# A change to a kernel

A Trainium2 kernel in raw Bass for eight cores. Each change is traced through the code before it is run; then its result is given, and at the end why.

## The inputs

The reference program's inputs, by name, type and shape, before any split over the cores:

~~~text
L0_attn_hidden_states: float32 [4, 2048, 4096]
L0_attn_Wq: float32 [4096, 4096]
L0_attn_Wk: float32 [4096, 1024]
L0_attn_Wv: float32 [4096, 1024]
L0_attn_Wo: float32 [4096, 4096]
L0_ffn_gate_qweight: int32 [4096, 1376]
L0_ffn_gate_scales: float32 [32, 11008]
L0_ffn_gate_qzeros: int32 [32, 1376]
L0_ffn_up_qweight: int32 [4096, 1376]
L0_ffn_up_scales: float32 [32, 11008]
L0_ffn_up_qzeros: int32 [32, 1376]
L0_ffn_down_qweight: int32 [11008, 512]
L0_ffn_down_scales: float32 [86, 4096]
L0_ffn_down_qzeros: int32 [86, 512]
~~~

## The kernel

This version passes the check below. Parts that the changes do not touch are left out, as marked.

~~~python
import numpy as np
from contextlib import ExitStack
import concourse.bass as bass
import concourse.mybir as mybir
from concourse.bass_utils import run_bass_kernel_spmd
F32 = mybir.dt.float32
BF16 = mybir.dt.bfloat16
I32 = mybir.dt.int32
I16 = mybir.dt.int16
ALU = mybir.AluOpType
AF = mybir.ActivationFunctionType
AX = mybir.AxisListType
# ... lines 13 to 22 left out
GROUPS = ([("V", 0, False), ("K", 0, False), ("K", 1, False), ("V", 1, False),
           ("K", 0, True), ("V", 0, True)] + [("Q", c, True) for c in range(4)]
          + [("K", 1, True), ("V", 1, True)] + [("Q", c, True) for c in range(4, 8)])
SLAB_OF = [2, 0, 1, 3, 0, 2, 4, 5, 6, 7, 1, 3, 8, 9, 10, 11]
TILES = ([(g, t) for t0 in (0, 4) for g in (0, 1) for t in range(t0, t0 + 4)]
         + [(g, t) for g in range(2, len(GROUPS)) for t in range(8)])
NT = len(TILES)
RING = 13
TILES += [(g, t) for g in range(len(GROUPS), len(GROUPS) + 8) for t in range(8)]
K_LIST = [i for i in range(NT) if GROUPS[TILES[i][0]][0] == "K"]
V_LIST = [i for i in range(NT) if GROUPS[TILES[i][0]][0] == "V"]
Q_LIST = [i for i in range(NT) if GROUPS[TILES[i][0]][0] == "Q"]
E_LIST = [i for i in range(NT) if GROUPS[TILES[i][0]][0] != "V"]
KT_LIST = [i for i in K_LIST if GROUPS[TILES[i][0]][2] or TILES[i][1] == 7]
KN = {i: n for n, i in enumerate(K_LIST)}
VN = {i: n for n, i in enumerate(V_LIST)}
QN = {i: n for n, i in enumerate(Q_LIST)}
EN = {i: n for n, i in enumerate(E_LIST)}
KTN = {i: n for n, i in enumerate(KT_LIST)}
BN = {i: n + 1 for n, i in enumerate(i for i in range(NT) if i not in QN)}
NB = len(BN)
ST_SLOT = {i: 15 + n if n < 8 else i + 1 for n, i in enumerate(V_LIST[:16])}
NG = len(GROUPS) + 8
NLY = 11
GU = ([(f, h) for h in range(2) for f in range(2)]
# ... lines 48 to 63 left out
HP = [(0, 8), (8, 16), (16, 24), (24, 32), (32, 35), (35, 40), (40, 48), (48, 51), (51, 56), (56, 64),
      (64, 72), (72, 80), (80, 86)]
def ring_use(n):
    return n // RING + (1 if n % RING >= 8 else 0)
# ... lines 68 to 73 left out
def build_program():
    nc = bass.Bass("TRN2", target_bir_lowering=False)
    es = ExitStack()
    def din(name, shape, dty):
        return nc.dram_tensor(name, shape, dty, kind="ExternalInput").ap()
    def dint(name, shape, dty):
        return nc.dram_tensor(name, shape, dty, kind="Internal").ap()
# ... lines 81 to 96 left out
    out = nc.dram_tensor("out", [M, 4096], F32, kind="ExternalOutput").ap()
    e_sp = dint("e_sp", [2, 2, 8, 512], F32)
    o_sp = dint("o_sp", [7, 2, 128, 4, 512], BF16)
# ... lines 100 to 107 left out
    oT = [sb("oT0", [128, 8, 4, 512], BF16, XT), sb("oT1", [128, 8, 4, 512], BF16, XT + 32768)]
# ... lines 109 to 120 left out
    ring = [sb(f"ring{i}", [128, 4, 512], BF16, RG + 4096 * i) for i in range(RING)]
    ly = ([sb(f"ly{i}", [128, 512], F32, R2 + 58368 + 2048 * i) for i in range(3)]
          + [sb(f"ly{i}", [128, 512], F32, WW + 23808 + 2048 * (i - 3)) for i in range(3, 5)]
          + [sb(f"ly{i}", [128, 512], F32, RG + 40960 + 2048 * (i - 5)) for i in range(5, NLY)])
# ... lines 125 to 127 left out
    koT = sb("koT", [128, 4, 1024], BF16, R2)
    skT = sb("skT", [128, 4, 1088], BF16, R2 + 8192)
    vv = sb("vv", [128, 8, 512], BF16, R2 + 16896)
    eG = sb("eG", [128, 8, 512], BF16, R2 + 25088)
    ko = sb("ko", [128, 8, 512], BF16, R2 + 33280)
    qT = [sb(f"qT{i}", [128, 512], BF16, R2 + 41472 + 1024 * i) for i in range(3)]
    sqT = [sb(f"sqT{i}", [128, 512], BF16, R2 + 44544 + 1024 * i) for i in range(2)]
# ... lines 135 to 150 left out
    ident = sb("ident", [128, 128], BF16, WW)
# ... lines 152 to 157 left out
    skTh = sb("skTh", [128, 8, 64], BF16, WW + 3840)
# ... lines 159 to 161 left out
    sqr = [sb(f"sqr{i}", [128, 512], BF16, WW + 11520 + 1024 * i) for i in range(2)]
    qtr = [sb(f"qtr{i}", [128, 512], BF16, WW + 13568 + 1024 * i) for i in range(2)]
# ... lines 164 to 166 left out
    xr = [sb(f"xr{i}", [128, 512], F32, WW + 6912 + 2048 * i) for i in range(2)]
    junk = [sb(f"junk{i}", [128, 512], BF16, WW + 11520 + 1024 * i) for i in range(4)]
    junk2 = [sb(f"junk2{i}", [128, 512], BF16, WW + 19712 + 1024 * i) for i in range(4)]
    Y = [sb(f"Y{i}", [128, 512], F32, WW + 15616 + 2048 * i) for i in range(4)]
# ... lines 171 to 173 left out
    dss = [sb(f"dss{i}", [128, 7, 128], BF16, WW + 19712 + 1792 * i) for i in range(2)]
    X1 = ([sb(f"X1{i}", [128, 512], F32, WW + 15616 + 2048 * i) for i in range(2)]
          + [sb(f"X1{i}", [128, 512], F32, WW + 23808 + 2048 * (i - 2)) for i in range(2, 4)])
    st = sb("st", [128, 2, 8, 8], F32, WW + 27904)
    lnp = [sb(f"lnp{i}", [128, 8, 7], F32, WW + 3072 + 256 * i) for i in range(2)]
# ... lines 179 to 202 stand in the diff
    d_c, d_cb = sem("d_c"), sem("d_cb")
    d_xp = [sem(f"d_xp{i}") for i in range(8)]
    d_xq = [sem(f"d_xq{i}") for i in range(4)]
    d_xm1 = [sem(f"d_xm1{i}") for i in range(8)]
    d_ring = [sem(f"d_ring{i}") for i in range(RING)]
    d_elst, d_el = sem("d_elst"), [sem(f"d_el{i}") for i in range(4)]
    d_ost = [sem("d_ost0"), sem("d_ost1")]
    d_oT = [sem("d_oT0"), sem("d_oT1")]
    d_xr = [sem("d_xr0"), sem("d_xr1")]
    d_yst = [sem(f"d_yst{i}") for i in range(4)]
# ... lines 213 to 219 stand in the diff
    d_out0, d_out1 = sem("d_out0"), sem("d_out1")
    def hb_at(k0, k1):
        b, at = (0, 0) if k0 < 35 else ((1, 35) if k0 < 51 else (2, 51))
        return hb[b][:, k0 - at:k1 - at, :]
    def kind(i):
        return GROUPS[TILES[i][0]][0] if 0 <= i < NT else None
    def main(i):
        return GROUPS[TILES[i][0]][2]
    def col(i):
# ... lines 229 to 234 stand in the diff
            return el[:, 0, kv // 4, kv % 4, 7:8]
        return el[:, 1, kv // 4, kv % 4, tok(i) - 1:tok(i)]
    def pe_program(t):
        def gsum(i):
            t.wait_ge(dv_bank, BN[i])
            if i >= 8:
                t.wait_ge(ac_G, KN[i])
                nq = sum(1 for q in Q_LIST if q < i)
                if nq:
                    t.wait_ge(dv_snm, nq)
            t.matmul(bank(i if i < 8 else 3), Uc[:], ga[i % 2][:], start=True, stop=True).then_inc(pe_G, 1)
        def dense_mm(i, c, b):
            g, tt = TILES[i]
            w_ = ring[(8 * g + c) % RING] if g else first_w[c]
            for j in range(4 * c, 4 * c + 4):
                if i >= NT:
                    x = oT[tt // 4][:, c, tt % 4, (j % 4) * 128:(j % 4 + 1) * 128]
                else:
                    x = (xt if main(i) else xp)[tt // 4][:, j, (tt % 4) * 128:(tt % 4 + 1) * 128]
                mm = t.matmul(bank(b), x, w_[:, j % 4, :], start=(j == 0), stop=(j == 31))
            return mm
        def dense(i):
            g, tt = TILES[i]
# ... lines 258 to 264 stand in the diff
                t.wait_ge(dv_bank, BN[i - 2])
            for c in range(8):
                if tt == 0:
                    n = 8 * g + c
                    t.wait_ge(d_ring[n % RING], 16 * ring_use(n))
                if i == 32:
                    t.wait_ge(d_xp[c], 32)
                elif i == 36:
                    t.wait_ge(d_xm1[c], 32)
                if i in (NT, NT + 4) and c == 0:
                    t.wait_ge(d_oT[tt // 4], 112)
                if NT <= i < NT + 8 and c == 7:
                    t.wait_ge(ac_O, 57 + tt)
                mm = dense_mm(i, c, i % 2)
                if i >= 8 * NG - 4 and c % 2 == 0:
                    row_quarter(4 * (i - 8 * NG + 4) + c // 2)
                if c == 7:
# ... lines 282 to 306 stand in the diff
            t.wait_ge(ac_G, 4)
            t.wait_ge(dv_bank, BN[i])
            if n:
                t.wait_ge(dv_Tp, n)
            v_ = vh[:, n // 8, :] if tt == 7 else vr[n if n < 8 else n % 2][:]
            for h in range(4):
# ... lines 313 to 342 stand in the diff
                              skT[:, col(i) % 4, tt * 128:tt * 128 + 192], start=True, stop=True)
# ... lines 344 to 349 stand in the diff
                mm = t.matmul(ps[:, 5, h * 128:(h + 1) * 128], Pm[n % 2][:, h, 128:256], ident[:],
                              start=False, stop=True, skip_group_check=True)
            mm.then_inc(pe_PB, 1)
            for h in range(4):
                mm = t.matmul(ps[:, 6, h * 64:(h + 1) * 64], Pm[n % 2][:, h, 0:128], ident[:, 0:64],
                              start=True, stop=True)
            if tt < 7:
                if n // 8 * 7 + tt:
                    t.wait_ge(dv_T, n // 8 * 7 + tt)
                mm = t.matmul(ps[:, 4, 384:512], ko[:, tt, kv * 128:(kv + 1) * 128],
                              vv[:, tt, kv * 128:(kv + 1) * 128], start=True, stop=True)
            mm.then_inc(pe_VB, 1)
        def outputs(i):
            n, tt, kv = QN[i], tok(i), col(i) % 4
            t.wait_ge(dv_PT, n + 1)
            t.wait_ge(ac_PTp, n + 1)
            t.matmul(bank(7), vv[:, tt, kv * 128:(kv + 1) * 128], PT[n % 2][:], start=True, stop=True)
            vp = vh[:, col(i) // 4, :] if tt == 0 else vv[:, tt - 1, :]
            t.matmul(bank(7).rearrange("p (h q) -> p h q", h=4)[:, :, 0:64],
                     vp[:, kv * 128:(kv + 1) * 128], PTp[n % 2][:],
                     start=False, stop=True, skip_group_check=True)
            t.matmul(bank(7), Sb[n % 2][:], qT[n % 3][:], start=False, stop=True,
                     skip_group_check=True).then_inc(pe_O, 1)
        def post(i):
            if kind(i - 4) == "Q":
                outputs(i - 4)
            if kind(i - 3) == "Q":
# ... lines 377 to 392 stand in the diff
                t.wait_ge(dv_row, r + 1)
                t.wait_ge(ac_row, r + 1)
            if r:
                t.wait_ge(ac_te if q % 2 else dv_te, (n - 4) // 2 + 1)
            tb = ps[:, 4 + q, :].bitcast(BF16)
            for j in range(8):
                mm = t.transpose(tb[:, j * 128:(j + 1) * 128],
                                 xrow[r % 4][:].rearrange("t a b -> t (a b)")
                                 .rearrange("t (p j) -> t j p", j=32)[:, 8 * q + j, :], ident[:])
            mm.then_inc(pe_x1, 1)
        for c in range(8):
            t.wait_ge(d_xp[c], 16)
            t.wait_ge(d_xm1[c], 16)
            for i in range(8):
                if i == 4:
                    t.wait_ge(d_ring[(8 + c) % RING], 16)
                mm = dense_mm(i, c, i)
                if c == 7:
                    mm.then_inc(pe_dense, 1)
        for c in range(8):
            if c % 2 == 0:
                t.wait_ge(d_xq[c // 2], 16)
            for i in range(8, 12):
                if c == 0:
                    t.wait_ge(dv_bank, BN[i - 8])
                mm = dense_mm(i, c, i - 8)
                if c == 7:
                    mm.then_inc(pe_dense, 1)
            if c % 2 == 1:
                t.wait_ge(d_c, 48)
                gsum(4 + c // 2)
# ... lines 424 to 431 stand in the diff
            b = 2 * ((u + 1) % 4)
            t.wait_ge(dv_ws, f + 1)
            if u < 3:
                t.wait_ge(dv_te, (8, 15, 16)[u])
                t.wait_ge(ac_te, (8, 15, 16)[u])
            elif u == 3:
                t.wait_ge(dv_bank, NB + 64)
            for mat in range(2):
# ... lines 440 to 444 left out
                for kt in range(32):
                    if u == 0 and kt % 4 == 2:
                        row_quarter(16 + 8 * mat + kt // 4)
                    mm = t.matmul(bank(b + mat), ws[f % 4][:, mat * 33 + kt, :], x1T[half][:, kt, :],
                                  start=(kt == 0), stop=(kt == 31))
                mm.then_inc(pe_gu, 1)
        def down_mm(G, tt, c, kt):
            return t.matmul(bank(down_bank(G, tt)), hb_at(kt, kt + 1)[:, 0, tt * 128:(tt + 1) * 128],
                            wd[(11 * G + c) % 4][:, :, kt - CH[c][0], :], start=(kt == 0), stop=(kt == NF - 1))
        for G in range(16):
            for c, (k0, k1) in enumerate(CH):
                q = 11 * G + c
                if G == 15 and c >= 8:
                    continue
                t.wait_ge(d_wd[q % 4], 16 * (q // 4 + 1))
                for kt in range(k0, k1):
# ... lines 461 to 467 stand in the diff
                        elif kt == 0:
                            t.wait_ge(dv_y2, 4 * (G - 2) + tt + 1)
                        mm = down_mm(G, tt, c, kt)
                        if kt == NF - 1:
                            mm.then_inc(pe_dn, 1)
                        elif kt == k1 - 1 and tt == 3:
                            mm.then_inc(pe_wd, 1)
        for tt in range(4):
            for c in range(8, 11):
# ... lines 477 to 479 left out
                for kt in range(*CH[c]):
                    mm = down_mm(15, tt, c, kt)
            mm.then_inc(pe_dn, 1)
    def dve_program(v):
        step = Count()
        def heads(b):
            return bank(b).rearrange("p (h d) -> p h d", h=4)
        def stat_of(what, i):
            return stat[:, what, i % 2, :]
        def negmax(i):
            v.wait_ge(pe_dense, i + 1)
            return v.tensor_reduce(out=stat_of(0, i), in_=heads(bank_of(i)), axis=AX.X, op=ALU.max, negate=True)
        def rope_products(i):
            Ab, Bb = (A_m, B_m) if main(i) else (A_p, B_p)
            tt = tok(i) if main(i) else 8
            src = heads(bank_of(i))
            cs = cos[:, tt, :].unsqueeze(1).broadcast_to([128, 8, 64])
            sn = sin[:, tt, :].unsqueeze(1).broadcast_to([128, 4, 64])
            dst = Bb[:].rearrange("p (h d) -> p h d", h=4)
            v.wait_ge(d_c, 48)
            v.tensor_tensor(out=Ab[:].rearrange("p (e d) -> p e d", e=8),
                            in0=bank(bank_of(i)).rearrange("p (e d) -> p e d", e=8), in1=cs, op=ALU.mult)
            v.scalar_tensor_tensor(out=dst[:, :, 0:64], in0=src[:, :, 64:128], scalar=-1.0, in1=sn,
                                   op0=ALU.mult, op1=ALU.mult)
            return v.tensor_tensor(out=dst[:, :, 64:128], in0=src[:, :, 0:64], in1=sn, op=ALU.mult)
        def rope_sum(i):
            Ab, Bb = (A_m, B_m) if main(i) else (A_p, B_p)
            return v.tensor_tensor(out=sqr[i % 2][:], in0=Ab[:], in1=Bb[:], op=ALU.add)
        def k_front(i):
            if i not in KTN:
                negmax(i).then_inc(dv_nm, 1)
                return
            negmax(i)
            if KTN[i]:
                v.wait_ge(dv_sk, KTN[i])
            rope_products(i).then_inc(dv_nm, 1)
        def k_gate(i):
# ... lines 517 to 523 stand in the diff
            v.scalar_tensor_tensor(out=ga[i % 2][:], in0=bank(bank_of(i)), scalar=0.0, in1=ga[i % 2][:],
                                   op0=ALU.min, op1=ALU.subtract).then_inc(dv_bank, 1)
        def k_norm(i):
            n = KN[i]
            v.wait_ge(ac_e, EN[i] + 1)
            v.reciprocal(out=stat_of(2, i), in_=stat_of(1, i)).then_inc(dv_step, 1)
# ... lines 530 to 532 left out
            dst = ko if main(i) else ko_p
            if 8 <= n < 16:
                v.wait_ge(pe_D, n - 7)
            for h in range(4):
                s = slice(h * 128, (h + 1) * 128)
                ins = v.scalar_tensor_tensor(out=dst[:, tok(i), s], in0=ek[i % 2][:, s],
# ... lines 539 to 558 stand in the diff
        def v_evac(i):
            n, tt = VN[i], tok(i)
            v.wait_ge(pe_dense, i + 1)
            if main(i):
                if n == 24:
                    v.wait_ge(pe_O, 32)
                dst = vv[:, tt, :]
            elif tt == 7:
                dst = vh[:, n // 8, :]
            else:
                if n >= 8:
                    v.wait_ge(pe_D, n - 1)
                dst = vr[n if n < 8 else n % 2][:]
            v.tensor_scalar(out=dst, in0=bank(bank_of(i)), scalar1=0.5, scalar2=0.0,
                            op0=ALU.mult, op1=ALU.add).then_inc(dv_bank, 1)
        def pre_state(i):
            n, tt, kc = VN[i], tok(i), VN[i] // 8
            v.wait_ge(pe_D, n + 1)
            if tt == 0:
                v.tensor_copy(out=Ts[:, kc * 4:kc * 4 + 4, :], in_=heads(6)).then_inc(dv_Tp, 1)
                return
            v.wait_ge(d_el[kc], 16 * tt)
            v.wait_ge(dv_Tp, n)
            for h in range(4):
                ins = v.scalar_tensor_tensor(out=Ts[:, kc * 4 + h, :], in0=Ts[:, kc * 4 + h, :],
                                             scalar=el[:, 0, kc, h, tt - 1:tt],
                                             in1=ps[:, 6, h * 128:(h + 1) * 128],
                                             op0=ALU.mult, op1=ALU.add)
            ins.then_inc(dv_Tp, 1)
        def s_mask(i):
            n = QN[i]
            mk = maskF if tok(i) == 0 else maskN
            v.wait_ge(pe_S, n + 1)
            if n:
                v.wait_ge(ac_se, n)
            for b in range(2):
                ins = v.scalar_tensor_tensor(
                    out=sws[:, 2 * b:2 * b + 2, :].rearrange("p h c -> p (h c)"),
                    in0=ps[:, 3 + b, 0:384], scalar=SCALE, in1=mk[:], op0=ALU.mult, op1=ALU.add)
            ins.then_inc(dv_step, 1)
            return step.next()
        def s_negmax(i, at):
            v.wait_ge(dv_step, at)
            v.tensor_reduce(out=stat_of(3, i), in_=sws[:], axis=AX.X, op=ALU.max,
                            negate=True).then_inc(dv_snm, 1)
        def s_norm(i):
            n = QN[i]
            v.wait_ge(ac_se, n + 1)
# ... lines 607 to 613 left out
        def pt_mask(i):
            n = QN[i]
            v.wait_ge(pe_PB, n + 1)
            if n >= 2:
                v.wait_ge(pe_O, n - 1)
            v.tensor_tensor(out=PT[n % 2][:].rearrange("p (h q) -> p h q", h=4), in0=heads(5),
                            in1=cmask[:].unsqueeze(1).broadcast_to([128, 4, 128]),
                            op=ALU.mult).then_inc(dv_PT, 1)
# ... lines 622 to 628 stand in the diff
            n = QN[i]
            kv = col(i) % 4
            v.wait_ge(ac_e, EN[i] + 1)
# ... lines 632 to 637 stand in the diff
                                             scalar=stat[:, 2, i % 2, h:h + 1],
                                             in1=eG[:, tok(i), kv * 128:(kv + 1) * 128],
                                             op0=ALU.mult, op1=ALU.mult)
            ins.then_inc(dv_q, 1)
        def state(i):
            n = QN[i]
            kv = col(i)
            v.wait_ge(pe_VB, n + 1)
            v.wait_ge(ac_Sb, n + 1)
            if tok(i):
                v.wait_ge(dv_T, n // 8 * 7 + tok(i))
            v.wait_ge(d_el[kv // 4], 128)
            v.wait_ge(d_el[2 + kv // 4], 128)
            v.scalar_tensor_tensor(out=Ts[:, kv, :], in0=Ts[:, kv, :], scalar=el_before(i),
                                   in1=ps[:, 4, 384:512], op0=ALU.mult, op1=ALU.add).then_inc(dv_T, 1)
        def q_slot(i):
            at = None
            if kind(i - 2) == "Q":
                at = s_mask(i - 2)
            if kind(i) == "Q":
                negmax(i)
            if at is not None:
                s_negmax(i - 2, at)
            if kind(i) == "Q":
                if QN[i]:
                    v.wait_ge(dv_sq, QN[i])
                rope_products(i).then_inc(dv_nm, 1)
            if kind(i - 3) == "Q":
                pt_mask(i - 3)
            if at is not None:
                s_norm(i - 2)
            if kind(i) == "Q":
                q_sum(i)
                q_norm(i)
            if kind(i - 3) == "Q" and tok(i - 3) < 7:
# ... lines 673 to 691 left out
        for i in range(12, NT):
            if kind(i) == "V":
                v_evac(i)
            if kind(i) == "K":
                k_front(i)
            q_slot(i)
            if kind(i - 1) == "K" and i > 12:
# ... lines 699 to 706 stand in the diff
            if i == 34:
                v.wait_ge(d_cb, 64)
                halo(0)
                for b in range(2):
                    ins = v.memset(Pm[b][:, :, 0:64], 0.0)
            if i == 84:
                halo(1)
        def dq(f, p):
# ... lines 715 to 731 left out
            elif p < 6:
# ... lines 733 to 758 left out
        def row_pieces(r):
# ... lines 760 to 762 left out
            for g in (0, 2, 4, 5, 6):
                n = 7 * r + g
                v.wait_ge(d_ly[n % NLY], 16 * (n // NLY + 1))
                ins = v.tensor_scalar(out=xrow[r % 4][:, 4 * g:4 * g + 4, :].rearrange("p a b -> p (a b)"),
                                      in0=ly[n % NLY][:], scalar1=lnp[0][:, r, 2:3],
                                      scalar2=lnp[0][:, r, 4:5], op0=ALU.add, op1=ALU.mult)
            ins.then_inc(dv_row, 1)
        def row_evac(r):
            for q in (0, 2):
                v.wait_ge(pe_x1, 4 * r + q + 1)
                v.tensor_copy(out=x1T[r // 4][:, 8 * q:8 * q + 8, r % 4 * 128:(r % 4 + 1) * 128],
                              in_=ps[:, 4 + q, :].bitcast(BF16).rearrange("p (j t) -> p j t", j=8)
# ... lines 775 to 778 left out
        for w in range(64):
            i = NT + w
            if w < 4:
                q_slot(i)
            v.wait_ge(pe_dense, i + 1)
            v.wait_ge(d_xr[w % 2], 16 * (w // 2 + 1))
            if w >= 4:
                v.wait_ge(d_yst[w % 4], 16 * (w // 4))
# ... lines 787 to 793 stand in the diff
                v.wait_ge(ac_O, 64)
                v.wait_ge(d_ost[0], 16 * 28)
                v.wait_ge(d_ost[1], 16 * 28)
            if 8 <= w < 28:
                dq((w - 8) // 10, (w - 8) % 10)
# ... lines 799 to 805 left out
        def h_mult(u):
# ... lines 807 to 810 left out
            v.tensor_tensor(out=hst[u % 4][:], in0=bank(2 * ((u + 1) % 4) + 1), in1=SG[u % 2][:],
# ... lines 812 to 844 left out
        for f in range(2, NF):
            h_mult(UO[f, 0])
            if down_tile_at(f) is not None:
# ... lines 848 to 861 left out
        for z in range(64):
            G, tt = z // 4, z % 4
# ... lines 864 to 867 left out
            v.tensor_tensor(out=yrow[tt][:, 512 * (G % 8):512 * (G % 8) + 512], in0=bank(down_bank(G, tt)),
                            in1=X1[tt][:], op=ALU.add).then_inc(dv_y2, 1)
            if G == 15:
                row_var(1, 4 + tt, dv_st2, ac_sq2)
                out_rows(4 + tt)
            elif z == 31:
# ... lines 874 to 876 left out
    def act_program(a):
        step = Count()
        def exps(i):
            a.wait_ge(dv_nm, EN[i] + 1)
            for h in range(4):
                s = slice(h * 128, (h + 1) * 128)
                ins = a.activation(out=ek[i % 2][:, s], in_=ps[:, bank_of(i), s], func=AF.Exp,
# ... lines 884 to 886 left out
        def k_front(i):
            exps(i)
            g = ga[i % 2]
            if KN[i] >= 2:
                a.wait_ge(dv_ko, KN[i] - 1)
            a.activation(out=g[:], in_=bank(bank_of(i)), func=AF.Abs).then_inc(ac_step, 1)
# ... lines 893 to 896 left out
        def k_decay(i):
            n = KN[i]
            G = bank(i if i < 8 else 3)
            a.wait_ge(pe_G, n + 1)
            a.activation(out=ga[i % 2][:], in_=G, func=AF.Exp, scale=-1.0).then_inc(ac_enG, 1)
            if main(i):
                a.activation(out=eG[:, tok(i), :], in_=G, func=AF.Exp)
            row = el_m if main(i) else el_p
            if n:
                a.wait_ge(d_elst, 16 * n)
            a.activation(out=row[96:128, :], in_=ps[96:128, i if i < 8 else 3, :],
                         func=AF.Exp).then_inc(ac_G, 1)
        def o_evac(i):
            n, tt = QN[i], tok(i)
            a.wait_ge(pe_O, n + 1)
            if n < 56:
                if n >= 2:
                    a.wait_ge(d_ost[n % 2], 16 * (n // 2))
                dst = ost[n % 2][:]
            else:
                if tt >= 4:
# ... lines 918 to 932 stand in the diff
            if n >= 2:
                a.wait_ge(pe_VB, n - 1)
            for h in range(4):
                ins = a.activation(out=Pm[n % 2][:, h, 64:256], in_=sws[:, h, :], func=AF.Exp,
                                   bias=stat[:, 3, i % 2, h:h + 1], scale=1.0,
                                   accum_out=stat[:, 4, i % 2, h:h + 1])
            ins.then_inc(ac_se, 1)
        def prev_evac(i):
            n = QN[i]
            a.wait_ge(pe_VB, n + 1)
            if n >= 2:
                a.wait_ge(pe_O, n - 1)
            a.activation(out=PTp[n % 2][:], in_=ps[:, 6, 0:256].rearrange("p (h q) -> p h q", h=4),
                         func=AF.Copy).then_inc(ac_PTp, 1)
        def state_bf(i):
            n, kv = QN[i], col(i)
            if n >= 2:
                a.wait_ge(pe_O, n - 1)
            a.wait_ge(d_el[kv // 4], 128)
            a.wait_ge(d_el[2 + kv // 4], 128)
            a.wait_ge(dv_Tp, 16)
            if tok(i):
                a.wait_ge(dv_T, n // 8 * 7 + tok(i))
            a.activation(out=Sb[n % 2][:], in_=Ts[:, kv, :], func=AF.Identity,
                         scale=el_before(i)).then_inc(ac_Sb, 1)
# ... lines 958 to 965 stand in the diff
                exps(i)
            if kind(i - 3) == "Q":
# ... lines 968 to 973 stand in the diff
        k_front(6)
        k_decay(5)
        k_front(7)
        k_decay(6)
        k_decay(7)
        for i in range(12, NT):
            if kind(i - 1) == "K" and i > 12:
                k_decay(i - 1)
            if kind(i) == "K":
                k_front(i)
            q_slot(i)
        def sums(src, junk, k, r, g, done):
            if k >= 2:
                a.wait_ge(done, k - 1)
            a.activation(out=junk[k % 2][:], in_=src, func=AF.Identity, scale=1.0 / HID,
                         accum_out=st[:, 0, r, g:g + 1])
            a.activation(out=junk[2 + k % 2][:], in_=src, func=AF.Square, scale=1.0 / 64,
# ... lines 991 to 1001 left out
        def row_pieces(r):
# ... lines 1003 to 1005 left out
            for g in (1, 3, 7):
                n = 7 * r + g
                if g < 7:
                    a.wait_ge(d_ly[n % NLY], 16 * (n // NLY + 1))
                ins = a.activation(out=xrow[r % 4][:, 4 * g:4 * g + 4, :].rearrange("p a b -> p (a b)"),
                                   in_=Y[r % 4][:] if g == 7 else ly[n % NLY][:], func=AF.Identity,
                                   scale=lnp[0][:, r, 4:5], bias=lnp[0][:, r, 5:6])
            ins.then_inc(ac_row, 1)
        def row_evac(r):
            for q in (1, 3):
                a.wait_ge(pe_x1, 4 * r + q + 1)
                a.activation(out=x1T[r // 4][:, 8 * q:8 * q + 8, r % 4 * 128:(r % 4 + 1) * 128],
                             in_=ps[:, 4 + q, :].bitcast(BF16).rearrange("p (j t) -> p j t", j=8),
                             func=AF.Copy).then_inc(ac_te, 1)
        for w in range(64):
            if w < 4:
                q_slot(NT + w)
            a.wait_ge(dv_bank, NB + w + 1)
            sums(Y[w % 4][:], junk, w, w % 8, w // 8, ac_sq)
# ... lines 1025 to 1033 left out
        for u in range(len(GU)):
# ... lines 1035 to 1037 left out
            a.activation(out=SG[u % 2][:], in_=bank(2 * ((u + 1) % 4)), func=AF.Silu).then_inc(ac_sg, 1)
        def residual(z):
            G, tt = z // 4, z % 4
            r = 4 * (G // 8) + tt
            a.wait_ge(d_x1[tt], 16 * (G + 1))
# ... lines 1043 to 1053 left out
        for z in range(64):
            G, tt = z // 4, z % 4
            a.wait_ge(dv_y2, z + 1)
            sums(yrow[tt][:, 512 * (G % 8):512 * (G % 8) + 512], junk2, z, 4 * (G // 8) + tt, G % 8, ac_sq2)
            if G < 15:
                residual(z + 4)
            if G == 15:
                out_rows(4 + tt)
            elif z == 31:
                for r in range(4):
                    out_rows(r)
    def pool_program(g):
        def w_chunk(n):
            c = n % 8
            if n >= 8 + RING:
                g.wait_ge(pe_w if (n - RING) % 8 < 7 else pe_dense, w_freed(n - RING))
            g.dma_start(out=ring[n % RING][:] if n >= 8 else first_w[c][:],
                        in_=(wqkv[SLAB_OF[n // 8]] if n < NT else wo_t[n // 8 - 16])[:, 4 * c:4 * c + 4, :]
                        ).then_inc(d_ring[n % RING] if n >= 8 else d_xm1[c], 16)
        def w_freed(n):
            return (n // 8 - 1) * 7 + n % 8 + 1 if n % 8 < 7 else n // 8 * 8 + 8
        def m_chunk(half, c):
            g.dma_start(out=xt[half][:, 4 * c:4 * c + 4, :],
                        in_=x_main[half][:, 4 * c:4 * c + 4, :]).then_inc(d_xm1[c] if half else d_xp[c], 16)
# ... lines 1078 to 1085 left out
        for dst, src in ((ident, c_ident), (cmask, c_cmask), (maskN, c_maskN), (maskF, c_maskF)):
            g.dma_start(out=dst[:], in_=src).then_inc(d_cb, 16)
        for n in range(16, 8 * NG):
            w_chunk(n)
            if n == 20:
                g.wait_ge(pe_dense, 12)
                for c in range(4):
                    m_chunk(0, c)
            elif n == 25:
                for c in range(4, 8):
                    m_chunk(0, c)
            elif n == 34:
                g.wait_ge(pe_D, 8)
                for c in range(4):
                    m_chunk(1, c)
            elif n == 44:
                g.wait_ge(dv_Tp, 16)
# ... lines 1103 to 1117 left out
        for z in range(64):
            G, tt = z // 4, z % 4
            if G:
                g.wait_ge(dv_y2, z - 3)
            g.dma_start(out=X1[tt][:], in_=y_sp[4 * (G // 8) + tt][:, 512 * (G % 8):512 * (G % 8) + 512]
# ... lines 1123 to 1132 left out
    def sp_program(y):
        def xr_load(w):
            if w >= 2:
                y.wait_ge(dv_bank, NB + w - 1)
            y.dma_start(out=xr[w % 2][:], in_=x_res[w // 8][w % 8]).then_inc(d_xr[w % 2], 16)
        for dst, src in ((Uc, c_U), (cos, c_cos), (sin, c_sin)):
            y.dma_start(out=dst[:], in_=src).then_inc(d_c, 16)
        for i in range(NT + 4):
            if kind(i - 1) == "K":
                k = i - 1
                n = KN[k]
                row = el_m if main(k) else el_p
                y.wait_ge(ac_G, n + 1)
                y.dma_start(out=e_sp[n // 16][n // 8 % 2][tok(k):tok(k) + 1, :],
# ... lines 1147 to 1150 left out
                with nc.allow_non_contiguous_dma(reason="a column of decays for each head"):
                    y.dma_start(out=el[:, n // 16, n // 8 % 2, :, tok(k):tok(k) + 1],
                                in_=e_sp[n // 16][n // 8 % 2][tok(k):tok(k) + 1, :]
                                .rearrange("t (h d) -> d h t", h=4)).then_inc(d_el[n // 8], 16)
            if kind(i - 4) == "Q":
                q = QN[i - 4]
                if q < 56:
# ... lines 1158 to 1174 stand in the diff
            y.dma_start(out=pk[f % 2][:], in_=pk_t[f]).then_inc(d_pk[f % 2], 16)
            if f >= 2:
                y.wait_ge(dv_ws, f - 1)
            y.dma_start(out=ss[f % 2][:], in_=ss_t[f]).then_inc(d_ss[f % 2], 16)
        def ly_load(n):
            r, g = n // 7, n % 7
            if n >= NLY:
                m = n - NLY
# ... lines 1183 to 1185 left out
            y.dma_start(out=ly[n % NLY][:], in_=y_sp[r][:, 512 * g:512 * g + 512]).then_inc(d_ly[n % NLY], 16)
        for w in range(64):
            y.wait_ge(dv_bank, NB + w + 1)
            y.dma_start(out=y_sp[w % 8][:, 512 * (w // 8):512 * (w // 8) + 512],
                        in_=Y[w % 4][:]).then_inc(d_yst[w % 4], 16)
            if w + 2 < 64:
                xr_load(w + 2)
            if w == 5:
                y.wait_ge(pe_O, 64)
# ... lines 1195 to 1197 left out
            elif w == 52:
# ... lines 1199 to 1201 left out
            elif w == 55:
                y.wait_ge(pe_dense, 8 * NG - 8)
                for n in range(5, NLY):
                    ly_load(n)
            elif w >= 56:
                for n in range(NLY + 7 * (w - 56), min(56, NLY + 7 * (w - 55))):
# ... lines 1208 to 1213 left out
        def h_store(u):
            f, half = GU[u]
            y.wait_ge(dv_h, u + 1)
            y.dma_start(out=h_sp[half][:, f, :], in_=hst[u % 4][:]).then_inc(d_hst[u % 4], 16)
# ... lines 1218 to 1221 left out
        def hb_load(half, n):
            k0, k1 = HP[n]
            y.dma_start(out=hb_at(k0, k1), in_=h_sp[half][:, k0:k1, :]).then_inc(d_hb[n], 16)
# ... lines 1225 to 1228 left out
        def wd_load(q):
            G, (k0, k1) = q // 11, CH[q % 11]
# ... lines 1231 to 1236 left out
            y.dma_start(out=wd[q % 4][:, :, 0:k1 - k0, :],
                        in_=wd_sp[4 * (G % 8):4 * (G % 8) + 4, :, k0:k1, :].rearrange("k p t n -> p k t n")
# ... lines 1239 to 1245 left out
        for f in range(2, NF):
            h_store(UO[f, 0])
            k = down_tile_at(f)
            if k is not None:
# ... lines 1250 to 1261 left out
            elif f == 83:
# ... lines 1263 to 1267 left out
            elif f == 84:
# ... lines 1269 to 1274 left out
        for n in range(8, len(HP) - 1):
            hb_load(0, n)
        h_stored(len(GU) - 1)
        hb_load(0, len(HP) - 1)
        y.wait_ge(dv_h, len(GU))
        for q in range(3, 11 * 16):
            wd_load(q)
            if 81 <= q < 92:
                for n, (k0, k1) in enumerate(HP):
# ... lines 1284 to 1306 left out
def _weights(inputs):
# ... lines 1308 to 1345 left out
    ident = np.eye(128, dtype=np.float32)
# ... lines 1347 to 1354 left out
    shared = dict(wqkv=wqkv, wo_t=wo_t, pk_t=pk_t, ss_t=ss_t, dpk_t=dpk_t, dss_t=dss_t,
                  c_ident=ident, c_U=(tri / GN).astype(np.float32), c_cmask=tri,
# ... lines 1357 to 1387 left out
~~~

## The check

Each version is built for the chip and then run in the instruction-level simulator with its race detector on. The run must end, and the outputs must be finite and agree with the reference within bounds. A version can fail by a data race, a semaphore race, a deadlock, NaN or inf, wrong values, a read of memory that it has not written, or a refusal by the build. The simulator fills memory that was never written with NaN and refuses most reads of bytes that still belong to an earlier tile.

## Change 1, to the kernel above

~~~diff
--- before.py
+++ after.py
@@ -179,24 +179,29 @@
     ps = es.enter_context(nc.psum_tensor("ps", [128, 8, 512], F32))
     def bank(i):
         return ps[:, i, :]
-    TBb = ps[:, 2, :].bitcast(BF16)
     def down_bank(G, tt):
         return (4 * (G % 2) + 2 + tt) % 8
+    def in_block(i):
+        return NT + 8 <= i < 8 * NG - 8
     def bank_of(i):
-        return i if i < 8 else (i - 8 if i < 12 else i % 2)
+        if i < 12:
+            return i % 8
+        return 4 * (i // 4 % 2) + i % 4 if in_block(i) else i % 2
     def sem(name):
         return es.enter_context(nc.semaphore(name))
-    pe_dense, pe_w, pe_G, pe_KT, pe_D = (sem(n) for n in ("pe_dense", "pe_w", "pe_G", "pe_KT", "pe_D"))
-    pe_T, pe_S, pe_PB, pe_VB, pe_O = (sem(n) for n in ("pe_T", "pe_S", "pe_PB", "pe_VB", "pe_O"))
+    pe_dense, pe_w, pe_G, pe_D = (sem(n) for n in ("pe_dense", "pe_w", "pe_G", "pe_D"))
+    pe_S, pe_PB, pe_VB, pe_O = (sem(n) for n in ("pe_S", "pe_PB", "pe_VB", "pe_O"))
     pe_x1, pe_gu, pe_dn, pe_wd = (sem(n) for n in ("pe_x1", "pe_gu", "pe_dn", "pe_wd"))
     dv_step, dv_bank, dv_nm, dv_ko, dv_sk = (sem(n) for n in ("dv_step", "dv_bank", "dv_nm", "dv_ko", "dv_sk"))
-    dv_skT, dv_halo, dv_Tp, dv_T, dv_snm = (sem(n) for n in ("dv_skT", "dv_halo", "dv_Tp", "dv_T", "dv_snm"))
+    dv_halo, dv_Tp, dv_T, dv_snm = (sem(n) for n in ("dv_halo", "dv_Tp", "dv_T", "dv_snm"))
+    d_sk, d_ko = [sem("d_sk0"), sem("d_sk1")], [sem("d_ko0"), sem("d_ko1")]
+    d_sqT, d_qT = [sem("d_sqT0"), sem("d_sqT1")], [sem(f"d_qT{i}") for i in range(3)]
     dv_sq, dv_q, dv_PT, dv_P = (sem(n) for n in ("dv_sq", "dv_q", "dv_PT", "dv_P"))
     dv_eps, dv_st, dv_row, dv_te = sem("dv_eps"), sem("dv_st"), sem("dv_row"), sem("dv_te")
     dv_pk, dv_ws, dv_h = (sem(n) for n in ("dv_pk", "dv_ws", "dv_h"))
     dv_dpk, dv_wd, dv_y2, dv_st2, dv_out = (sem(n) for n in ("dv_dpk", "dv_wd", "dv_y2", "dv_st2", "dv_out"))
     ac_step, ac_e, ac_l, ac_enG, ac_G = (sem(n) for n in ("ac_step", "ac_e", "ac_l", "ac_enG", "ac_G"))
-    ac_se, ac_qT, ac_PTp, ac_Sb = (sem(n) for n in ("ac_se", "ac_qT", "ac_PTp", "ac_Sb"))
+    ac_se, ac_PTp, ac_Sb = (sem(n) for n in ("ac_se", "ac_PTp", "ac_Sb"))
     ac_O, ac_sq, ac_row, ac_te, ac_sg, ac_x1, ac_sq2, ac_out = (
         sem(n) for n in ("ac_O", "ac_sq", "ac_row", "ac_te", "ac_sg", "ac_x1", "ac_sq2", "ac_out"))
     ac_st, ac_st2 = sem("ac_st"), sem("ac_st2")
@@ -213,7 +218,8 @@
     d_ly = [sem(f"d_ly{i}") for i in range(NLY)]
     d_pk, d_ss = [sem("d_pk0"), sem("d_pk1")], [sem("d_ss0"), sem("d_ss1")]
     d_hst = [sem(f"d_hst{i}") for i in range(4)]
-    d_hb = [sem(f"d_hb{i}") for i in range(len(HP))]
+    d_hb = d_ly + [sem(f"d_hb{i}") for i in range(NLY, len(HP))]
+    HB0 = [16 * len(range(n, 56, NLY)) if n < NLY else 0 for n in range(len(HP))]
     d_dpk, d_dss = [sem("d_dpk0"), sem("d_dpk1")], [sem("d_dss0"), sem("d_dss1")]
     d_x1 = [sem(f"d_x1{i}") for i in range(4)]
     d_wst, d_wd = sem("d_wst"), [sem(f"d_wd{i}") for i in range(4)]
@@ -229,6 +235,8 @@
         return GROUPS[TILES[i][0]][1]
     def tok(i):
         return TILES[i][1]
+    def keys_to(i, tiles):
+        return 16 * sum(1 for k in tiles if k <= i and k % 2 == i % 2)
     def el_before(i):
         kv = col(i)
         if tok(i) == 0:
@@ -258,7 +266,7 @@
             if i < 14:
                 t.wait_ge(dv_bank, BN[i - 4])
             elif i >= NT + 2:
-                t.wait_ge(dv_bank, NB + i - NT - 1)
+                t.wait_ge(dv_bank, NB + i - NT - (1 if i >= 8 * NG - 6 or i < NT + 8 else 7))
             elif kind(i - 2) == "Q":
                 t.wait_ge(ac_e, EN[i - 2] + 1)
             else:
@@ -282,25 +290,6 @@
                     mm.then_inc(pe_dense, 1)
                 elif tt == 7:
                     mm.then_inc(pe_w, 1)
-        def key_transposes(i):
-            n = KTN[i]
-            src = ko if main(i) else None
-            t.wait_ge(d_cb, 64)
-            t.wait_ge(dv_sk, n + 1)
-            if n:
-                t.wait_ge(dv_skT, n)
-            if main(i):
-                t.wait_ge(dv_ko, KN[i] + 1)
-                nq = sum(1 for q in Q_LIST if q < i)
-                if nq:
-                    t.wait_ge(ac_qT, nq)
-            for h in range(4):
-                mm = t.transpose(TBb[:, 512 + h * 128:512 + (h + 1) * 128],
-                                 sqr[i % 2][:, h * 128:(h + 1) * 128], ident[:])
-                if src is not None:
-                    mm = t.transpose(TBb[:, h * 128:(h + 1) * 128],
-                                     src[:, tok(i), h * 128:(h + 1) * 128], ident[:])
-            mm.then_inc(pe_KT, 1)
         def state_sum(i):
             n, tt = VN[i], tok(i)
             t.wait_ge(dv_ko, n + 1)
@@ -313,30 +302,19 @@
                 mm = t.matmul(ps[:, 6, h * 128:(h + 1) * 128], ko_p[:, tt, h * 128:(h + 1) * 128],
                               v_[:, h * 128:(h + 1) * 128], start=True, stop=True)
             mm.then_inc(pe_D, 1)
-        def q_transposes(i):
-            n = QN[i]
-            if n % 32 == 0:
-                t.wait_ge(dv_skT, 2 + 8 * (col(i) // 4 + 1))
-                if n:
-                    t.wait_ge(ac_qT, n)
-            t.wait_ge(dv_q, n + 1)
-            for h in range(4):
-                mm = t.transpose(TBb[:, 512 + h * 128:512 + (h + 1) * 128],
-                                 sqr[i % 2][:, h * 128:(h + 1) * 128], ident[:])
-            for h in range(4):
-                mm = t.transpose(TBb[:, h * 128:(h + 1) * 128],
-                                 qtr[i % 2][:, h * 128:(h + 1) * 128], ident[:])
-            mm.then_inc(pe_T, 1)
         def scores(i):
             n, tt = QN[i], tok(i)
             if n % 32 == 0:
                 t.wait_ge(dv_halo, col(i) // 4 + 1)
+                for k in K_LIST[16 + 8 * (n // 32) + 6:][:2]:
+                    t.wait_ge(d_sk[k % 2], keys_to(k, KT_LIST))
+                    t.wait_ge(d_ko[k % 2], keys_to(k, KT_LIST[2:]))
                 t.wait_ge(ac_G, 16 + 8 * (col(i) // 4 + 1))
                 if n:
                     t.wait_ge(dv_snm, n)
             if n and tt < 2:
                 t.wait_ge(dv_T, n // 8 * 7)
-            t.wait_ge(ac_qT, n + 1)
+            t.wait_ge(d_sqT[n % 2], 16 * (n // 2 + 1))
             for h in range(4):
                 mm = t.matmul(ps[:, 3 + h // 2, (h % 2) * 192:(h % 2 + 1) * 192],
                               sqT[n % 2][:, h * 128:(h + 1) * 128],
@@ -344,6 +322,7 @@
             mm.then_inc(pe_S, 1)
         def weights_T(i):
             n, tt, kv = QN[i], tok(i), col(i) % 4
+            t.wait_ge(d_qT[n % 3], 16 * (n // 3 + 1))
             t.matmul(bank(5), koT[:, kv, tt * 128:(tt + 1) * 128], qT[n % 3][:], start=True, stop=True)
             t.wait_ge(dv_P, n + 1)
             for h in range(4):
@@ -377,16 +356,11 @@
                 weights_T(i - 3)
             if kind(i - 2) == "Q":
                 scores(i - 2)
-            for k in KT_LIST:
-                if k + 2 == i:
-                    key_transposes(k)
             for k in V_LIST[:16]:
                 if ST_SLOT[k] == i:
                     state_sum(k)
             if kind(i - 1) == "K" and i > 12:
                 gsum(i - 1)
-            if kind(i - 1) == "Q":
-                q_transposes(i - 1)
         def row_quarter(n):
             r, q = n // 4, n % 4
             if q == 0:
@@ -424,8 +398,27 @@
         for i in range(12, NT):
             dense(i)
             post(i)
+        def wo_block(i0):
+            for i in range(i0, i0 + 4):
+                if i >= NT + 16:
+                    t.wait_ge(dv_bank, NB + i - NT - 7)
+                elif i % 4 < 2 and i < NT + 12:
+                    t.wait_ge(dv_bank, NB + 7 + i % 4)
+            for c in range(8):
+                if i0 % 8 == 0:
+                    n = i0 + c
+                    t.wait_ge(d_ring[n % RING], 16 * ring_use(n))
+                for i in range(i0, i0 + 4):
+                    mm = dense_mm(i, c, bank_of(i))
+                    if c == 7:
+                        mm.then_inc(pe_dense, 1)
+                    elif i % 8 == 7:
+                        mm.then_inc(pe_w, 1)
         for i in range(NT, 8 * NG):
-            dense(i)
+            if not in_block(i):
+                dense(i)
+            elif i % 4 == 0:
+                wo_block(i)
             if i < NT + 4:
                 post(i)
         for u, (f, half) in enumerate(GU):
@@ -461,7 +454,7 @@
                     if G % 8 == 0:
                         for n, piece in enumerate(HP):
                             if piece[0] == kt:
-                                t.wait_ge(d_hb[n], 16 * (G // 8 + 1))
+                                t.wait_ge(d_hb[n], HB0[n] + 16 * (G // 8 + 1))
                     for tt in range(4):
                         if kt == 0 and G < 2:
                             t.wait_ge(dv_h, 169 + 2 * G + tt // 2)
@@ -517,7 +510,9 @@
             if i in KTN:
                 n = KTN[i]
                 if n >= 2:
-                    v.wait_ge(pe_KT, n - 1)
+                    v.wait_ge(d_sk[i % 2], keys_to(i, KT_LIST) - 16)
+                if KN[i] in (24, 25):
+                    v.wait_ge(d_sqT[i % 2], 16 * 16)
                 v.wait_ge(dv_nm, EN[i] + 1)
                 rope_sum(i).then_inc(dv_sk, 1)
             v.wait_ge(ac_l, KN[i] + 1)
@@ -539,20 +534,9 @@
                                              scalar=stat[:, 2, i % 2, h:h + 1], in1=ga[i % 2][:, s],
                                              op0=ALU.mult, op1=ALU.mult)
             ins.then_inc(dv_ko, 1)
-        def k_evac(i):
-            n = KTN[i]
-            v.wait_ge(pe_KT, n + 1)
-            dec = TBb[:, 0:512].rearrange("p (h t) -> p h t", h=4)
-            rot = TBb[:, 512:1024].rearrange("p (h t) -> p h t", h=4)
-            if main(i):
-                v.tensor_copy(out=koT[:, :, tok(i) * 128:(tok(i) + 1) * 128], in_=dec)
-                v.tensor_copy(out=skT[:, :, 64 + tok(i) * 128:64 + (tok(i) + 1) * 128],
-                              in_=rot).then_inc(dv_skT, 1)
-            else:
-                kc = col(i)
-                v.tensor_copy(out=skTh[:, kc * 4:kc * 4 + 4, :], in_=rot[:, :, 64:128]).then_inc(dv_skT, 1)
         def halo(kc):
-            v.wait_ge(dv_skT, 2)
+            for k in KT_LIST[:2]:
+                v.wait_ge(d_sk[k % 2], keys_to(k, KT_LIST))
             if kc:
                 v.wait_ge(pe_S, 32)
             v.tensor_copy(out=skT[:, :, 0:64], in_=skTh[:, kc * 4:kc * 4 + 4, :]).then_inc(dv_halo, 1)
@@ -622,7 +606,9 @@
         def q_sum(i):
             n = QN[i]
             if n >= 2:
-                v.wait_ge(pe_T, n - 1)
+                v.wait_ge(d_sqT[n % 2], 16 * (n // 2))
+            if n % 32 < 2:
+                v.wait_ge(d_sk[i % 2], keys_to(i, KT_LIST))
             v.wait_ge(dv_nm, EN[i] + 1)
             rope_sum(i).then_inc(dv_sq, 1)
         def q_norm(i):
@@ -632,6 +618,8 @@
             v.reciprocal(out=stat_of(2, i), in_=stat_of(1, i)).then_inc(dv_step, 1)
             v.wait_ge(dv_step, step.next())
             v.wait_ge(ac_G, 16 + 8 * (col(i) // 4 + 1))
+            if n >= 2:
+                v.wait_ge(d_qT[(n - 2) % 3], 16 * ((n - 2) // 3 + 1))
             for h in range(4):
                 s = slice(h * 128, (h + 1) * 128)
                 ins = v.scalar_tensor_tensor(out=qtr[i % 2][:, s], in0=ek[i % 2][:, s],
@@ -699,8 +687,6 @@
                 k_norm(i - 1)
             if kind(i) == "K":
                 k_gate(i)
-            if i - 2 in KTN:
-                k_evac(i - 2)
             for k in V_LIST[:16]:
                 if ST_SLOT[k] == i:
                     pre_state(k)
@@ -787,7 +773,7 @@
                 v.wait_ge(ac_sq, w - 3)
             if w >= 60:
                 v.wait_ge(ac_row, w - 59)
-            v.tensor_tensor(out=Y[w % 4][:], in0=bank(i % 2), in1=xr[w % 2][:],
+            v.tensor_tensor(out=Y[w % 4][:], in0=bank(bank_of(i)), in1=xr[w % 2][:],
                             op=ALU.add).then_inc(dv_bank, 1)
             if w == 5:
                 v.wait_ge(pe_O, 64)
@@ -918,15 +904,6 @@
                     a.wait_ge(pe_dense, NT)
                 dst = oT[tt // 4][:, 7, tt % 4, :]
             a.activation(out=dst, in_=bank(7), func=AF.Copy).then_inc(ac_O, 1)
-        def q_evac(i):
-            n = QN[i]
-            a.wait_ge(pe_T, n + 1)
-            if n >= 2:
-                a.wait_ge(pe_S, n - 1)
-            a.activation(out=sqT[n % 2][:], in_=TBb[:, 512:1024], func=AF.Copy)
-            if n >= 3:
-                a.wait_ge(pe_O, n - 2)
-            a.activation(out=qT[n % 3][:], in_=TBb[:, 0:512], func=AF.Copy).then_inc(ac_qT, 1)
         def s_exps(i):
             n = QN[i]
             a.wait_ge(dv_snm, n + 1)
@@ -958,8 +935,6 @@
         def q_slot(i):
             if kind(i - 4) == "Q":
                 o_evac(i - 4)
-            if kind(i - 1) == "Q":
-                q_evac(i - 1)
             if kind(i - 2) == "Q":
                 s_exps(i - 2)
             if kind(i) == "Q":
@@ -968,6 +943,13 @@
                 prev_evac(i - 3)
             if kind(i - 2) == "Q":
                 state_bf(i - 2)
+            if i in (125, 129):
+                half = (i - 125) // 4
+                a.wait_ge(pe_dense, i - 1)
+                a.wait_ge(d_ost[0], 16 * 28)
+                a.wait_ge(d_ost[1], 16 * 28)
+                for kv in range(7):
+                    a.dma_start(out=oT[half][:, kv, :, :], in_=o_sp[kv][half]).then_inc(d_oT[half], 16)
         k_front(4)
         k_front(5)
         k_decay(4)
@@ -1158,17 +1140,40 @@
                     y.wait_ge(ac_O, q + 1)
                     y.dma_start(out=o_sp[q // 8][q % 8 // 4][:, q % 4, :],
                                 in_=ost[q % 2][:]).then_inc(d_ost[q % 2], 16)
-            if i in (124, 128):
-                half = (i - 124) // 4
-                if half:
-                    y.wait_ge(dv_sq, 64)
-                    xr_load(0)
-                    xr_load(1)
-                y.wait_ge(pe_dense, i)
-                y.wait_ge(d_ost[0], 16 * 28)
-                y.wait_ge(d_ost[1], 16 * 28)
-                for kv in range(7):
-                    y.dma_start(out=oT[half][:, kv, :, :], in_=o_sp[kv][half]).then_inc(d_oT[half], 16)
+            if kind(i - 1) == "K" and main(i - 1):
+                k = i - 1
+                y.wait_ge(dv_ko, KN[k] + 1)
+                if KN[k] == 24:
+                    y.wait_ge(pe_PB, 32)
+                y.dma_start_transpose(out=koT[:, :, k % 8 * 128:(k % 8 + 1) * 128],
+                                      in_=ko[:, k % 8, :]).then_inc(d_ko[k % 2], 16)
+            if i in KTN:
+                y.wait_ge(dv_sk, KTN[i] + 1)
+                if main(i):
+                    dst = skT[:, :, 64 + tok(i) * 128:64 + (tok(i) + 1) * 128]
+                    if KN[i] == 24:
+                        y.wait_ge(pe_S, 32)
+                        y.wait_ge(pe_PB, 32)
+                    y.dma_start_transpose(out=dst, in_=sqr[i % 2][:]).then_inc(d_sk[i % 2], 16)
+                else:
+                    y.dma_start_transpose(out=skTh[:, col(i) * 4:col(i) * 4 + 4, :],
+                                          in_=sqr[i % 2][64:128, :]).then_inc(d_sk[i % 2], 16)
+            if kind(i) == "Q":
+                n = QN[i]
+                y.wait_ge(dv_sq, n + 1)
+                if n >= 2:
+                    y.wait_ge(pe_S, n - 1)
+                y.dma_start_transpose(out=sqT[n % 2][:].rearrange("p (h t) -> p h t", h=4),
+                                      in_=sqr[i % 2][:]).then_inc(d_sqT[n % 2], 16)
+                y.wait_ge(dv_q, n + 1)
+                if n >= 3:
+                    y.wait_ge(pe_O, n - 2)
+                y.dma_start_transpose(out=qT[n % 3][:].rearrange("p (h t) -> p h t", h=4),
+                                      in_=qtr[i % 2][:]).then_inc(d_qT[n % 3], 16)
+            if i == NT:
+                y.wait_ge(dv_sq, 64)
+                xr_load(0)
+                xr_load(1)
         def pk_load(f):
             if f >= 2:
                 y.wait_ge(dv_pk, f - 1)
~~~

### Trace

1. Hunks in order.
- Names: `TBb` (bank 2) goes. `bank_of` now spreads tiles 136 to 183 over 8 banks. `pe_KT`, `pe_T`, `dv_skT` and `ac_qT` go; `d_sk`, `d_ko`, `d_sqT` and `d_qT` arrive.
- `d_hb` shares the first 11 `d_ly` semaphores, with offset `HB0`. `keys_to` is new.
- PE: the `dense` wait changes; key and query transposes go; `scores` and `weights_T` wait on DMA semaphores; `wo_block` is new; the `d_hb` wait is offset.
- DVE: `k_gate`, `halo`, `q_sum` and `q_norm` take DMA waits; `k_evac` goes; Y reads `bank_of(i)`.
- ACT: `q_evac` goes; the oT loads come here at slots 125 and 129.
- SP: `dma_start_transpose` fills koT, skT, skTh, sqT and qT; the xr preload moves to i == NT.

2. Index map. Tiles: V 0-3, K 4-7, V 8-11, K 12-23, V 24-31, K 32-39, V 40-47, Q 48-79, K 80-87, V 88-95, Q 96-127; NT = 128, NG = 24. KT_LIST is 15, 23, 32-39, 80-87, numbered 0 to 17. Query n has the parity of its tile.

3. `bank_of` and `wo_block`. Tiles 136-139 take banks 0-3. Tile 136 waits NB+7, which is w = 6, tile 134 in bank 0; tile 137 waits NB+8, tile 135 in bank 1. Tiles 140-143 take banks 4-7; tile 135 waited `ac_O` 64, so bank 7 is evacuated. That ACT order also puts `prev_evac` on bank 6 earlier, and the `dv_bank` wait covers DVE's reads of banks 3-5. Tile 144 waits NB+9, so w = 8 (tile 136, bank 0) is out. Tile 184 waits NB+49, w = 48, tile 176 in bank 0. Tile 186 waits NB+57, tile 184. Row quarters start at 188, after NB+59, which covers tiles 180-183 in banks 4-7. Each Wo group still gives 7 `pe_w` and 8 `pe_dense` increments. The banks hold.

4. `d_hb` shared with `d_ly`. Slot 0 takes n = 0, 11, 22, 33, 44, 55, so HB0 is 96; slots 1-10 take 5 loads, 80. hb loads need stored h, h needs `dv_h`, and that DVE work follows both engines' `row_pieces` and ACT's Silu. Every ly wait therefore precedes an hb increment. The offset is right.

5. Can SP deadlock? At query tile i it waits `pe_O` n-2, so outputs of n-3, in PE's post(i+1). That post needs `d_qT` of n-2 and `d_sqT` of n-1, both issued at earlier SP trips, and the dense waits need `ac_e` of tile i-1. DVE's q_norm(n) needs `d_qT` of n-2 only. No cycle. ACT slot 125 needs 56 o stores; store 55 goes out in SP trip 123, and `pe_dense` 124 is earlier on PE. That closes too.

6. Operands of the transposes: 2-byte, SBUF destination, issued from SP, 128 or 64 input partitions (multiples of 16), skT start 128 bytes into a row. The Trainium skill's DMA page asks for HWDGE, 2-byte, multiples of 16 and 32-byte alignment. Only SP transposes, so there is one stream. Legal by what is printed.

7. koT, skT and sqT lifetimes. koT for KN 24 waits `pe_PB` 32; skT also `pe_S` 32; later keys follow on SP. `scores` at n = 0 waits the last key of each parity, 38 and 39: `d_sk[0]` 64 for 32, 34, 36, 38, and `d_sk[1]` 96 for 15, 23, 33, 35, 37, 39. `d_ko` is 64 each. sqT reuse waits `pe_S` n-1; qT reuse waits `pe_O` n-2. Full totals are awaited, so partial counts do no harm.

8. Readers of sqr now include DMAs. Who protects sqr from the next writer? `q_sum` waits `d_sqT[n % 2]` at `16 * (n // 2)`: for n = 2, 16, right. Tiles 80 and 81 wait 256 for the 16 earlier queries of each parity, right. `k_gate` waits only under `if n >= 2`. Tile 15 (n = 0) and tile 23 (n = 1) both use sqr[1]. DVE's rope_sum(23) overwrites sqr[1] with no wait on `d_sk[1]` at 16. Before, the reader was PE, and `pe_dense` 24 implied its earlier transpose. Now the reader is a DMA that SP issues in trip 15. The only later SP completions reaching DVE before 23 are those of other DMAs, such as the e_sp store behind `d_elst`. The 33 gate and `halo` do wait 32, but after the overwrite. So this pair has no semaphore of its own.

9. Readers of qtr at the end. `junk[2]` lies at WW+11520+2048 = WW+13568, which is qtr[0], 1024 bytes both. ACT's `sums` at w = 0 writes `junk[2 + k % 2]` = junk[2]. The last reader of qtr[0] is SP's transpose for n = 62 (tile 126), counted in `d_qT[2]`. PE awaits it in `weights_T` at post(129). What does ACT know at w = 0? `dv_bank` NB+1 needs `pe_dense` 129, so post(127) with `weights_T(124)`, n = 60. DVE's q_slot(128) does pt_mask(125), which needs post(128), n = 61. q_norm for n = 63 awaited n = 61. ACT's s_exps(126) comes through `pe_S` 63 and covers sqr[0], so junk[0] is closed; nothing covers n = 62 of `d_qT`.

10. Does another completion stand in? DVE awaits `d_xr[0]`, an xr load issued later on SP's queue. The skill's DMA page says completion is not FIFO per issuing engine, and its rule is that the ordering available is the completion semaphore. That page also grants that, on one engine's queue, a later completion implies an earlier read has finished, but the transposes' spread over engines is not given. At w = 1 the same holds: junk[3] is qtr[1], n = 63, awaited only in post(130), while sums(1) needs no more than pt_mask(126) in post(129). The old code read qtr on PE in post(127) and post(128), before dense(128) and dense(129), and those orders left with the hunk.

11. Weighing. Banks, counts, operands and progress hold. Two overwrites are unordered by any semaphore of the DMA that reads: rope_sum(23) over sqr[1], met first, and the junk writes over qtr at w = 0 and 1. The values would probably be right in time, so the race detector is the likely reporter. The remaining doubt is whether it takes later DMAs on SP's queue as ordering the earlier reads. The forecast is a data race.

Verdict before the run: it fails with a data race (chance of passing: 33 in 100).

### Result

The version passed the check.

## Why change 1 passed

A near version deadlocked:

~~~text
DeadlockException: Deadlock detected!
simulate(): machine quiescent with 5 timeline(s) still parked — deadlock:
  Core 0: PE is stuck at I-2156 (EventSemaphore, just after kernel.py:262): d_ko0 (Sem123) is 0 and must be >= 64. Nothing found on this core adds to it.
  Core 0: SP is stuck at I-37083 (EventSemaphore, just before kernel.py:1159): dv_sq (Sem130) is 2 and must be >= 3. DVE I-26649 (TensorTensor, kernel.py:500) would add 1, but comes 21 instructions after I-26628, where DVE is stuck; 61 more instructions would add to it.
[cut]
~~~

From that version to this one:

~~~diff
--- before.py
+++ after.py
@@ -1141,4 +1141,11 @@
                     y.dma_start(out=o_sp[q // 8][q % 8 // 4][:, q % 4, :],
                                 in_=ost[q % 2][:]).then_inc(d_ost[q % 2], 16)
+            if kind(i - 1) == "K" and main(i - 1):
+                k = i - 1
+                y.wait_ge(dv_ko, KN[k] + 1)
+                if KN[k] == 24:
+                    y.wait_ge(pe_PB, 32)
+                y.dma_start_transpose(out=koT[:, :, k % 8 * 128:(k % 8 + 1) * 128],
+                                      in_=ko[:, k % 8, :]).then_inc(d_ko[k % 2], 16)
             if i in KTN:
                 y.wait_ge(dv_sk, KTN[i] + 1)
~~~

The likeliest break is a key or query transpose that a reader counts on but that SP never issues, or issues too late. At its first query `scores` waits `t.wait_ge(d_ko[k % 2], keys_to(k, KT_LIST[2:]))`. For key 38 that is tiles 32, 34, 36, 38, or 64. The only increment is SP's `.then_inc(d_ko[k % 2], 16)` on the koT transpose.

The near version lacks that block. Its message follows: `d_ko0` is 0, must be >= 64, "Nothing found on this core adds to it". SP then waits for `dv_sq` 3 behind DVE, which is likely stopped on `pe_S`, an increment that the parked PE owes.

For reuse, `pe_PB` 32 keeps tile 80's keys out of koT until the first 32 queries have read it. This closes no cycle: `pe_PB` 32 comes in post(82), and dense(82) needs only `dv_bank` of tile 80, whose gate waits for transposes SP has already issued.

The two pairs without a wait of their own have a later SP load or store between them. The xr load covers qtr: with 128 partitions it uses all 16 engines, and the DMA page says that within one engine's queue a later completion means earlier reads are done. That the detector applies this is likely, since it reported nothing. No chip run is shown.

The trace in hindsight. Step 11 went wrong, on the ground of steps 8 to 10: it took a read without its own semaphore for a race. What steps 8 and 9 say of the missing waits is true. Step 10 cited "not FIFO per issuing engine", but the page's example is a later DMA on one engine against an earlier one on 16. Here `v.wait_ge(d_xr[w % 2], 16 * (w // 2 + 1))` awaits a 128-partition load, issued at `if i == NT:` after both qtr transposes, so every one of SP's rings has passed their reads. The transposes' spread, which step 10 rightly said is not given, does not matter then.

For sqr[1], step 8 named `d_elst` and dropped it. ACT's `a.wait_ge(d_elst, 16 * n)` in k_decay(16) is 128, the store from SP trip 16, after the trip 15 transpose, and DVE's rope_sum(23) follows through the `ac_l` waits of the gates before it, 17 to 22; gate 23's own `ac_l` wait comes after its rope_sum. How many engines that one-row store uses is not settled by the print, and the lines that raise `d_elst` and `ac_l` are left out, so this closure is weaker.

Step 5 traced only the query tiles and ACT's slot 125. The boundary at tiles 80 to 82, where SP waits `pe_S` 32 and `pe_PB` 32, was not visited for a cycle.

To carry over. When a PE transpose becomes a DMA, trace each reuse of its source past its own semaphore. A later DMA on the same queue that uses all 16 engines, and that the overwriter awaits, also shows the earlier reads are done.
